# Prologue split of weights and context rebalanced over the scalar, vector and GpSimd engines, with the first gate/up matmul group moved ahead of the last batch's tail

A Trainium2 kernel in raw Bass, reviewed for correctness before it was run.

## The reference

~~~python
import numpy as np
import jax
import jax.numpy as jnp
def _softmax(x, axis=-1):
    return jax.nn.softmax(x, axis=axis)
def _gelu(x):
    return jax.nn.gelu(x, approximate=True)
def _silu(x):
    return jax.nn.silu(x)
def _sigmoid(x):
    return jax.nn.sigmoid(x)
def _layernorm(x, axis=-1, eps=1e-05):
    m = jnp.mean(x, axis=axis, keepdims=True)
    v = jnp.var(x, axis=axis, keepdims=True)
    return (x - m) / jnp.sqrt(v + eps)
def _scatter_add(tgt, idx, src, axis=0):
    return tgt.at[idx].add(src)
def _segment_sum(src, seg, n):
    return jax.ops.segment_sum(src, seg, n)
kernel_name = 'mk_xattn_ffn_d1_seqx_r4_00b82a'
def setup_inputs(seed: int=0):
    np.random.seed(seed)
    _w = jnp.asarray
    def _rec_inputs():
        import jax
        import jax.numpy as jnp
        _rk = jax.random.key(seed)
        x = -0.0003929 + 0.9999 * jax.random.normal(jax.random.fold_in(_rk, 1), (8, 100, 512), jnp.float32)
        _lenS = 100 - jax.random.randint(jax.random.fold_in(_rk, 7), (8,), 0, max(1, 100 // 4) + 1, jnp.int32)
        _lenS2 = 361 - jax.random.randint(jax.random.fold_in(_rk, 8), (8,), 0, max(1, 361 // 4) + 1, jnp.int32)
        _ctx_2048P = jax.random.normal(jax.random.fold_in(_rk, 11), (8, 16, 512), jnp.float32)
        _ctx_2048c = jax.random.dirichlet(jax.random.fold_in(_rk, 511), 0.3 * jnp.ones((16,), jnp.float32), (8, 361))
        _ctx_2048t = jnp.einsum('bsk,bkd->bsd', _ctx_2048c, _ctx_2048P)
        _ctx_2048t = _ctx_2048t * jax.lax.rsqrt(jnp.mean(jnp.square(_ctx_2048t)) + 1e-12) * 0.953939
        ctx_2048 = -0.000514642 + 1.00011 * (_ctx_2048t + 0.3 * jax.random.normal(jax.random.fold_in(_rk, 611), (8, 361, 512), jnp.float32))
        return (x, ctx_2048)
    x, ctx_2048 = _rec_inputs()
    def _L0_xattn_setup():
        import jax, jax.numpy as jnp
        import numpy as np
        DIM = 512
        NHEADS = 32
        HEAD_DIM = DIM // NHEADS
        EPS = 1e-06
        def _rmsnorm(t):
            return t * jax.lax.rsqrt(jnp.mean(t * t, axis=-1, keepdims=True) + EPS)
        key = jax.random.key(seed)
        kx, kc, kq, kk, kv = jax.random.split(key, 5)
        x = jax.random.normal(kx, (2, 1024, DIM), dtype=jnp.float32)
        context = jax.random.normal(kc, (2, 128, DIM), dtype=jnp.float32)
        std = 0.02
        Wq = jax.random.normal(kq, (DIM, DIM), dtype=jnp.float32) * std
        Wk = jax.random.normal(kk, (DIM, DIM), dtype=jnp.float32) * std
        Wv = jax.random.normal(kv, (DIM, DIM), dtype=jnp.float32) * std
        return {'x': x, 'context': context, 'Wq': Wq, 'Wk': Wk, 'Wv': Wv}
    _L0_xattn_all = _L0_xattn_setup()
    _L0_xattn_in = {k: v for k, v in _L0_xattn_all.items() if k in ('Wq', 'Wk', 'Wv')}
    del _L0_xattn_all
    def _L0_ffn_setup():
        import jax, jax.numpy as jnp
        import numpy as np
        B, S, D = (2, 512, 512)
        MOE_D = 352
        E = 16
        K = 6
        ALPHA = 0.001
        def _moe_forward(x, gate_w, w_gate, w_up, w_down):
            b, s, d = x.shape
            T = b * s
            h = x.reshape(T, d)
            logits = h @ gate_w.T
            scores = jax.nn.softmax(logits.astype(jnp.float32), axis=-1)
            topk_w, topk_idx = jax.lax.top_k(scores, K)
            cw = jnp.zeros((T, E), jnp.float32)
            cw = cw.at[jnp.arange(T)[:, None], topk_idx].add(topk_w)
            y = jnp.zeros((T, d), x.dtype)
            for e in range(E):
                g = h @ w_gate[e].T
                u = h @ w_up[e].T
                out = jax.nn.silu(g) * u @ w_down[e].T
                y = y + cw[:, e:e + 1].astype(x.dtype) * out
            counts = jnp.sum(jax.nn.one_hot(topk_idx.reshape(b, s * K), E, dtype=jnp.float32), axis=1)
            ce = counts * (E / (s * K))
            scores_bse = scores.reshape(b, s, E)
            aux = jnp.mean(jnp.sum(ce * scores_bse.mean(axis=1), axis=1)) * ALPHA
            return (y.reshape(b, s, d), aux)
        key = jax.random.key(seed)
        ks = jax.random.split(key, 5)
        sd = 1.0 / np.sqrt(D)
        sm = 1.0 / np.sqrt(MOE_D)
        return {'x': jax.random.normal(ks[0], (B, S, D), jnp.float32), 'gate_w': jax.random.normal(ks[1], (E, D), jnp.float32) * sd, 'w_gate': jax.random.normal(ks[2], (E, MOE_D, D), jnp.float32) * sd, 'w_up': jax.random.normal(ks[3], (E, MOE_D, D), jnp.float32) * sd, 'w_down': jax.random.normal(ks[4], (E, D, MOE_D), jnp.float32) * sm}
    _L0_ffn_all = _L0_ffn_setup()
    _L0_ffn_in = {k: v for k, v in _L0_ffn_all.items() if k in ('gate_w', 'w_gate', 'w_up', 'w_down')}
    del _L0_ffn_all
    return {'x': x, 'ctx_2048': ctx_2048, 'L0_xattn_Wq': _L0_xattn_in['Wq'], 'L0_xattn_Wk': _L0_xattn_in['Wk'], 'L0_xattn_Wv': _L0_xattn_in['Wv'], 'L0_ffn_gate_w': _L0_ffn_in['gate_w'], 'L0_ffn_w_gate': _L0_ffn_in['w_gate'], 'L0_ffn_w_up': _L0_ffn_in['w_up'], 'L0_ffn_w_down': _L0_ffn_in['w_down']}
def reference(x, ctx_2048, L0_xattn_Wq, L0_xattn_Wk, L0_xattn_Wv, L0_ffn_gate_w, L0_ffn_w_gate, L0_ffn_w_up, L0_ffn_w_down):
    import jax
    import jax.numpy as jnp
    def _L0_xattn_ref(x, context, Wq, Wk, Wv):
        import jax, jax.numpy as jnp
        import numpy as np
        DIM = 512
        NHEADS = 32
        HEAD_DIM = DIM // NHEADS
        EPS = 1e-06
        def _rmsnorm(t):
            return t * jax.lax.rsqrt(jnp.mean(t * t, axis=-1, keepdims=True) + EPS)
        b, n, _ = x.shape
        m = context.shape[1]
        q = x @ Wq.T
        k_raw = context @ Wk.T
        v_raw = context @ Wv.T
        q = q.reshape(b, n, NHEADS, HEAD_DIM).transpose(0, 2, 1, 3)
        kv = jnp.concatenate([k_raw, v_raw], axis=-1)
        kv = kv.reshape(b, m, NHEADS, HEAD_DIM, 2)
        k = kv[..., 0].transpose(0, 2, 1, 3)
        v = kv[..., 1].transpose(0, 2, 1, 3)
        q = _rmsnorm(q)
        k = _rmsnorm(k)
        scale = HEAD_DIM ** (-0.5)
        scores = jnp.einsum('bhnd,bhmd->bhnm', q, k) * scale
        attn = jax.nn.softmax(scores, axis=-1)
        out = jnp.einsum('bhnm,bhmd->bhnd', attn, v)
        return out.transpose(0, 2, 1, 3).reshape(b, n, NHEADS * HEAD_DIM)
    def _L0_ffn_ref(x, gate_w, w_gate, w_up, w_down):
        import jax, jax.numpy as jnp
        import numpy as np
        B, S, D = (2, 512, 512)
        MOE_D = 352
        E = 16
        K = 6
        ALPHA = 0.001
        def _moe_forward(x, gate_w, w_gate, w_up, w_down):
            b, s, d = x.shape
            T = b * s
            h = x.reshape(T, d)
            logits = h @ gate_w.T
            scores = jax.nn.softmax(logits.astype(jnp.float32), axis=-1)
            topk_w, topk_idx = jax.lax.top_k(scores, K)
            cw = jnp.zeros((T, E), jnp.float32)
            cw = cw.at[jnp.arange(T)[:, None], topk_idx].add(topk_w)
            y = jnp.zeros((T, d), x.dtype)
            for e in range(E):
                g = h @ w_gate[e].T
                u = h @ w_up[e].T
                out = jax.nn.silu(g) * u @ w_down[e].T
                y = y + cw[:, e:e + 1].astype(x.dtype) * out
            counts = jnp.sum(jax.nn.one_hot(topk_idx.reshape(b, s * K), E, dtype=jnp.float32), axis=1)
            ce = counts * (E / (s * K))
            scores_bse = scores.reshape(b, s, E)
            aux = jnp.mean(jnp.sum(ce * scores_bse.mean(axis=1), axis=1)) * ALPHA
            return (y.reshape(b, s, d), aux)
        y, _aux = _moe_forward(x, gate_w, w_gate, w_up, w_down)
        return y
    x = x + _L0_xattn_ref(_layernorm(x, axis=-1), ctx_2048, L0_xattn_Wq, L0_xattn_Wk, L0_xattn_Wv)
    x = x + _L0_ffn_ref(_layernorm(x, axis=-1), L0_ffn_gate_w, L0_ffn_w_gate, L0_ffn_w_up, L0_ffn_w_down)
    return x
_drawn_inputs = setup_inputs
def setup_inputs(seed=0):
    import zlib
    import numpy as np
    out = dict(_drawn_inputs(seed))
    spreads = {}
    factors = {}
    for name, (base, spread) in spreads.items():
        noise = np.random.default_rng([zlib.crc32(name.encode()), seed]).standard_normal(out[name].shape)
        drawn = base * np.exp(spread * noise) if base else spread * noise
        out[name] = jnp.asarray(drawn.astype(out[name].dtype))
    for name, factor in factors.items():
        out[name] = (out[name] * factor).astype(out[name].dtype)
    return out
~~~

## The kernel before

This version passed the check below.

Parts that the change does not touch are left out, as marked.

~~~python
import math
from contextlib import ExitStack
import concourse.bass as bass
from concourse import mybir
F32 = mybir.dt.float32
F32R = mybir.dt.float32r
F16 = mybir.dt.float16
ALU = mybir.AluOpType
ACT = mybir.ActivationFunctionType
AX = mybir.AxisListType
P = 128
LN_EPS = 1e-5
RMS_EPS = 1e-6
TOP_K = 6
GUESS_SCALE = -0.5 * math.log(2.0) / 2 ** 23
GUESS_BIAS = 0.5 * math.log(2.0) * (127 - 0.043)
def xattn_moe_program(nc, x, ctx_t, w_kvq, gate_t, w_moe, eye, out_t):
    B, N, D = x.shape
    _, _, KT, M = ctx_t.shape
    E = gate_t.shape[2]
    TILES = w_moe.shape[0]
    FE = TILES * P // E
    H = 32
    HD = D // H
    HV = HD + 1
    T = B * N
    NH = T // 2
    CT = 2 * P
    MT = [(0, P), (P, P), (2 * P, M - 2 * P)]
    PAIRS = H // 2
    HG = 4
    GH = H // HG
    UNITS = HG * len(MT)
    KQ = 4
    TR = 9
    PER = 11
    EPER = PER * P // FE
    ITER = TILES // PER
    assert PER * P == EPER * FE and ITER * PER == TILES and D == KT * P and T == 2 * NH
    GROUPS = [(0, 4), (4, 8), (8, 11)]
    HSLOT = [0, 1, 2, 3, 4, 5, 6, 7, 1, 2, 3]
    WR = 4
    CASES = [(0, 0), (0, 1), (1, 0)]
    scratch = nc.dram_tensor("combine_scratch", (E, T), F32, kind="Internal").ap()
    with ExitStack() as ctx:
        def sem(name):
            return ctx.enter_context(nc.semaphore(name))
        def tensors(stack):
            return (lambda name, shape, dt=F32: stack.enter_context(nc.sbuf_tensor(name, shape, dt)),
                    lambda name, shape, dt=F32: stack.enter_context(nc.psum_tensor(name, shape, dt)))
# ... lines 51 to 80 left out
        ss = sb("ss", [P, KQ, H])
        ms, guess = sb("ms", [P, 2, H]), sb("guess", [P, 2, H])
        nt = [sb(f"nt{i}", [P, 2, H]) for i in range(4)]
        rinv = sb("rinv", [P, KQ, H])
# ... lines 85 to 110 left out
        raw_dn = [sb(f"raw_dn{i}", [P, D]) for i in range(WR)]
        gu_parts = [[sb(f"gu_hi{i}", [P, 2, KT, P], F32R), sb(f"gu_lo{i}", [P, 2, KT, P], F32R)] for i in range(WR)]
        dn_parts = [[sb(f"dn_hi{i}", [P, D], F32R), sb(f"dn_lo{i}", [P, D], F32R)] for i in range(8)]
        a_parts = [[sb(f"a_hi{i}", [P, T], F32R), sb(f"a_lo{i}", [P, T], F32R)] for i in range(8)]
        cw_b = [sb(f"cw_b{i}", [P, T]) for i in range(EPER)]
        act_g = [sb(f"act_g{i}", [P, NH]) for i in range(2)]
        act_u = [sb(f"act_u{i}", [P, NH]) for i in range(2)]
        act_f = [sb(f"act_f{i}", [P, NH]) for i in range(2)]
        g_bank = ps("g_bank", [P, 2, 512])
        u_bank = ps("u_bank", [P, 2, 512])
        y_bank = ps("y_bank", [P, 4, 512])
        eye_in, gate_in = sem("eye_in"), sem("gate_in")
        w_in = [sem(f"w_in{i}") for i in range(3)]
        ctx_in, x_in, xres_in = sem("ctx_in"), sem("x_in"), sem("xres_in")
        consts = sem("consts")
        id16_made = sem("id16_made")
        w_hi_made, w_lo_made = sem("w_hi_made"), sem("w_lo_made")
        c_hi_made, c_lo_made = sem("c_hi_made"), sem("c_lo_made")
        bn_x, var_x, rstd_x, xn_made = sem("bn_x"), sem("var_x"), sem("rstd_x"), sem("xn_made")
        xt_made, x_hi_made, x_lo_made = sem("xt_made"), sem("x_hi_made"), sem("x_lo_made")
        kq_done, v_done = sem("kq_done"), sem("v_done")
        sq_made, ss_made, raw_copied = sem("sq_made"), sem("ss_made"), sem("raw_copied")
        ms_made, guess_made, newton, rinv_made = sem("ms_made"), sem("guess_made"), sem("newton"), sem("rinv_made")
        kn_made, p_hi_made, p_lo_made = sem("kn_made"), sem("p_hi_made"), sem("p_lo_made")
        v_copied = sem("v_copied")
        tr_done, tr_used = sem("tr_done"), sem("tr_used")
        scores_done, probs_made, pv_done, o_normed = sem("scores_done"), sem("probs_made"), sem("pv_done"), sem("o_normed")
        o_inv_made, x1_made = sem("o_inv_made"), sem("x1_made")
        bn_h, var_h, rstd_h, hn_made = sem("bn_h"), sem("var_h"), sem("rstd_h"), sem("hn_made")
        ht_done, ht_made, h_hi_made, h_lo_made = sem("ht_done"), sem("ht_made"), sem("h_hi_made"), sem("h_lo_made")
        x1t_done, x1t_made = sem("x1t_done"), sem("x1t_made")
        lg_done, lg_made, negm_made, pexp_made = sem("lg_done"), sem("lg_made"), sem("negm_made"), sem("pexp_made")
# ... lines 143 to 153 left out
        def wait(eng, semaphore, value):
            if not isinstance(value, int) or value > 0:
                eng.wait_ge(semaphore, value)
        def carry_wait():
# ... lines 158 to 182 left out
        ITEM = [(0, MT[0][1]), (0, MT[1][1]), (0, MT[2][1]), (1, N)]
        LAST_TR = [3, 5, 7, 9]
# ... lines 185 to 197 left out
        def _(sp):
            sp.dma_start(w_raw[:, 0, :, :], w_kvq[:, 0, :, :]).then_inc(w_in[0], 16)
            sp.dma_start(c_raw[:, :, :], ctx_t[0]).then_inc(ctx_in, 16)
            for j in range(1, 3):
                sp.dma_start(w_raw[:, j, :, :], w_kvq[:, j, :, :]).then_inc(w_in[j], 16)
            sp.dma_start(id32[:, :], eye).then_inc(eye_in, 16)
            sp.dma_start(xin[:, :], x[0]).then_inc(x_in, 16)
            sp.dma_start(gate_w[:, :, :], gate_t).then_inc(gate_in, 16)
            with sp.Fori(1, B) as n:
                sp.wait_ge(c_hi_made, n * 2)
                sp.wait_ge(c_lo_made, n * 2)
                sp.dma_start(c_raw[:, :, :], ctx_t[bass.ds(n, 1)].rearrange("o p k m -> (o p) k m")).then_inc(ctx_in, 16)
                sp.wait_ge(xn_made, n)
                sp.dma_start(xin[:, :], x[bass.ds(n, 1)].rearrange("o t d -> (o t) d")).then_inc(x_in, 16)
# ... lines 212 to 249 left out
            sp.wait_ge(out_written, 16 * 2 * KT)
        @block.gpsimd
        def _(pool):
            pool.dma_start(xres[:, :], x[0]).then_inc(xres_in, 16)
            nc.gpsimd.memset(minus_half[:, :], -0.5).then_inc(consts, 1)
            nc.gpsimd.memset(guess_bias[:, :], GUESS_BIAS).then_inc(consts, 1)
            nc.gpsimd.memset(ln_eps[:, :], LN_EPS).then_inc(consts, 1)
            nc.gpsimd.memset(ss[:, :, :], 1.0).then_inc(consts, 1)
            for i in range(2):
                nc.gpsimd.memset(q_blk[i][:, :, :], 0.0).then_inc(consts, 1)
                nc.gpsimd.memset(v_ext[i][:, :, :, :], 1.0).then_inc(consts, 1)
            nc.gpsimd.memset(sc_ext[:, E:E + 1], -1.0).then_inc(consts, 1)
            nc.gpsimd.memset(sc_ext[:, E + 1:E + 2], -2.0).then_inc(consts, 1)
            nc.gpsimd.memset(top_s[:, TOP_K:TOP_K + 1], -1.0).then_inc(consts, 1)
            nc.gpsimd.memset(top_s[:, TOP_K + 1:8], -2.0).then_inc(consts, 1)
            pool.wait_ge(consts, 3)
            def normed(n, i):
                rows = ITEM[i][1]
                pool.wait_ge(raw_copied, KQ * n + (i + 1))
                pool.wait_ge(rinv_made, n * 2 + (i // 2 + 1))
                wait(pool, p_hi_made, KQ * n + (i - 1))
                wait(pool, p_lo_made, KQ * n + (i - 1))
                nc.gpsimd.tensor_tensor(kn[i % 2][0:rows, :].rearrange("p (h d) -> p h d", d=HD),
                                        k_raw[i][0:rows, :].rearrange("p (h d) -> p h d", d=HD),
                                        rinv[0:rows, i, :].unsqueeze(2).broadcast_to([rows, H, HD]), ALU.mult).then_inc(kn_made, 1)
            def layer_scale(t, mv, out, var_made, stat_made, scale_made):
                pool.wait_ge(stat_made, (t + 1) * 2)
                nc.gpsimd.tensor_tensor(out[:, 0:1], mv[:, 1:2], ln_eps[0:N, :], ALU.add).then_inc(var_made, 1)
                pool.wait_ge(var_made, t + 1)
                nc.gpsimd.tensor_tensor(out[:, 1:2], out[:, 0:1], minus_half[0:N, 0:1], ALU.pow).then_inc(scale_made, 1)
            def one(b, par, n, c, m):
                if c is not None:
                    layer_scale(c, mv_h, rstd_hb, var_h, bn_h, rstd_h)
                    pool.wait_ge(x1_made, c + 1)
                    nc.gpsimd.dma_start(xres[:, :], x[bass.ds(c + 1, 1)].rearrange("o t d -> (o t) d")).then_inc(xres_in, 16)
                if n is not None:
                    normed(n, 2)
                    normed(n, 3)
                if m is not None:
                    layer_scale(m, mv_x, rstd_xb, var_x, bn_x, rstd_x)
                    normed(m, 0)
                    normed(m, 1)
            layer_scale(0, mv_x, rstd_xb, var_x, bn_x, rstd_x)
            normed(0, 0)
            normed(0, 1)
            batches(pool, one)
            layer_scale(B - 1, mv_h, rstd_hb, var_h, bn_h, rstd_h)
        @block.scalar
        def _(act):
            def split_w(j):
                act.wait_ge(w_in[j], 16)
                nc.scalar.activation(w_parts[0][:, j, :, :], w_raw[:, j, :, :], ACT.Copy).then_inc(w_hi_made, 1)
            def exps(b, j):
                rows = MT[j % 3][1]
                act.wait_ge(scores_done, b * UNITS + (j + 1))
                wait(act, pv_done, b * UNITS + (j - 1))
                nc.scalar.activation(probs[j % 2][0:rows, :].rearrange("p (a t) -> p a t", a=2),
                                     s_bank[0:rows, :, 0:4 * N], ACT.Exp, scale=float(HD) ** -0.5).then_inc(probs_made, 1)
            def squares(n, i):
                rows = ITEM[i][1]
                act.wait_ge(kq_done, KQ * n + (i + 1))
                wait(act, ss_made, KQ * n + (i - 1))
                nc.scalar.activation(sq[i % 2][0:rows, :], kq_bank[0:rows, i % 2, :], ACT.Square,
                                     scale=float(HD) ** -0.5).then_inc(sq_made, 1)
                wait(act, kn_made, KQ * (n - 1) + (i + 1))
                nc.scalar.activation(k_raw[i][0:rows, :], kq_bank[0:rows, i % 2, :], ACT.Copy).then_inc(raw_copied, 1)
            def rsqrt_guess(n, r):
                act.wait_ge(ms_made, n * 2 + (r + 1))
                nc.scalar.activation(guess[:, :, :], ms[:, :, :].bitcast(mybir.dt.int32), ACT.Exp, scale=GUESS_SCALE,
                                     bias=guess_bias[:, :]).then_inc(guess_made, 1)
            def part_hi(n, i):
                step, rows = ITEM[i]
                act.wait_ge(kn_made, KQ * n + (i + 1))
                wait(act, tr_done, parts_free(n, i))
                src = kn[i % 2][0:rows, :].rearrange("p (h d) -> p h d", d=HD).unsqueeze(2).broadcast_to([rows, H, 2, HD])
                dst = stack4[i % 2][0:rows, :, 0:4:2, :] if step else stack4[i % 2][0:rows, :, 0:2, :]
                nc.scalar.activation(dst, src, ACT.Copy).then_inc(p_hi_made, 1)
            def copy_v(n, mt, par):
                rows = MT[mt][1]
                act.wait_ge(v_done, n * 3 + (mt + 1))
                wait(act, pv_done, (n - 1) * UNITS)
                if isinstance(n, int):
                    act.wait_ge(consts, 8)
                nc.scalar.activation(v_ext[par][0:rows, mt, :, 0:HD], v_bank[0:rows, :].rearrange("p (h d) -> p h d", d=HD),
                                     ACT.Copy).then_inc(v_copied, 1)
            def q_block(n, r, par):
                act.wait_ge(tr_done, n * TR + (8 + r))
                wait(act, scores_done, (n - 1) * UNITS)
                src = tr_bank[:, :].rearrange("p (a t) -> p a t", a=8)
                for h in range(2):
                    last = nc.scalar.activation(q_blk[par][64 * h:64 * h + 64, 8 * r:8 * r + 8, h * N:(h + 1) * N],
                                                src[64 * h:64 * h + 64, :, 0:N], ACT.Copy)
                last.then_inc(tr_used, 1)
            def context_hi(m, r):
                act.wait_ge(ctx_in, (m + 1) * 16)
                wait(act, v_done, (m - 1) * 3 + (2 + r))
                wait(act, kq_done, (m - 1) * KQ + (2 + r))
                cols = slice(CT, M) if r else slice(0, CT)
                nc.scalar.activation(c_parts[0][:, :, cols], c_raw[:, :, cols], ACT.Copy).then_inc(c_hi_made, 1)
            def one(b, par, n, c, m):
                q = 1 - par
                for j in range(UNITS):
                    if b is not None:
                        exps(b, j)
                    if n is not None:
                        if j == 0:
                            part_hi(n, 0)
                            act.wait_ge(xt_made, n + 1)
                            wait(act, kq_done, n * KQ)
                            nc.scalar.activation(x_parts[0][:, :, :], xt[:, :, :], ACT.Copy).then_inc(x_hi_made, 1)
                            squares(n, 2)
                        if j == 1:
# ... lines 362 to 376 left out
                        if j == 9:
                            q_block(n, 1, q)
                    if m is not None:
                        if j == 5:
                            context_hi(m, 0)
                        if j == 7:
                            context_hi(m, 1)
                        if j == 8:
                            squares(m, 0)
                        if j == 10:
                            squares(m, 1)
                        if j == 11:
                            rsqrt_guess(m, 0)
                    if c is not None:
                        tail(c, j)
            def tail(c, j):
                if j == 4:
                    act.wait_ge(ht_made, c + 1)
                    nc.scalar.activation(h_parts[0][:, :, bass.ds(c * N, N)], ht[:, :, :], ACT.Copy).then_inc(h_hi_made, 1)
                if j == 8:
                    act.wait_ge(negm_made, c + 1)
                    nc.scalar.activation(pexp[:, :], lg[:, :], ACT.Exp, bias=neg_m[:, :],
                                         accum_out=pinv[:, 0:1]).then_inc(pexp_made, 1)
            act.wait_ge(consts, 2)
            split_w(0)
            context_hi(0, 0)
            context_hi(0, 1)
            split_w(1)
            squares(0, 0)
            squares(0, 1)
            split_w(2)
            rsqrt_guess(0, 0)
            batches(act, one)
            def split_gu(i, p):
                act.wait_ge(gu_in[p % WR], loads(i, p) * 16)
                nc.scalar.activation(gu_parts[p % WR][0][:, :, :, :].rearrange("p a k f -> p (a k f)"),
                                     raw_gu[p % WR][:, :], ACT.Copy).then_inc(gu_hi_made, 1)
            split_gu(0, 0)
            split_gu(0, 1)
            for j in range(UNITS):
                tail(B - 1, j)
            act.wait_ge(cw_made, B)
            def silu(t, half):
                act.wait_ge(g_done, t * 2 + (half + 1))
                wait(act, gu_mult, t * 2 + (half - 1))
                nc.scalar.activation(act_g[half][:, :], g_bank[:, half, 0:NH], ACT.Silu).then_inc(silu_made, 1)
            def tile(i, p):
                t = i * PER + p
                if p + 2 < PER or not isinstance(i, int) or i < ITER - 1:
                    split_gu(i + (p + 2) // PER, (p + 2) % PER)
                for half in range(2):
                    silu(t, half)
                    act.wait_ge(af_made, t * 2 + (half + 1))
                    nc.scalar.activation(a_parts[HSLOT[p]][0][:, half * NH:(half + 1) * NH], act_f[half][:, :],
                                         ACT.Copy).then_inc(a_hi_made, 1)
                act.wait_ge(dn_in[p % WR], loads(i, p) * 16)
                nc.scalar.activation(dn_parts[HSLOT[p]][0][:, :], raw_dn[p % WR][:, :], ACT.Copy).then_inc(dn_hi_made, 1)
            hidden_tiles(act, tile, lambda i, g: None)
        @block.vector
        def _(dve):
            def split_w(j):
                dve.wait_ge(w_hi_made, j + 1)
                nc.vector.tensor_tensor(w_parts[1][:, j, :, :], w_raw[:, j, :, :], w_parts[0][:, j, :, :].bitcast(F32),
                                        ALU.subtract).then_inc(w_lo_made, 1)
            def sums(n, i):
                rows = ITEM[i][1]
                dve.wait_ge(sq_made, KQ * n + (i + 1))
                if isinstance(n, int):
                    dve.wait_ge(consts, 4)
                nc.vector.tensor_reduce(ss[0:rows, i, :], sq[i % 2][0:rows, :].rearrange("p (h d) -> p h d", d=HD),
                                        AX.X, ALU.add).then_inc(ss_made, 1)
            def variances(n, r):
                dve.wait_ge(ss_made, KQ * n + 2 * (r + 1))
                nc.vector.tensor_scalar(ms[:, :, :], ss[:, 2 * r:2 * r + 2, :], RMS_EPS, None, ALU.add).then_inc(ms_made, 1)
            def rsqrt(n, r):
                dve.wait_ge(guess_made, n * 2 + (r + 1))
                wait(dve, kn_made, KQ * (n - 1) + 2 * (r + 1))
                t = (n * 2 + r) * 5
                y = guess
                for k, out in enumerate((nt[3], rinv)):
                    nc.vector.scalar_tensor_tensor(nt[0][:, :, :], ms[:, :, :], -0.5, y[:, :, :], ALU.mult, ALU.mult).then_inc(newton, 1)
                    dve.wait_ge(newton, t + (3 * k + 1))
                    nc.vector.tensor_tensor(nt[1][:, :, :], nt[0][:, :, :], y[:, :, :], ALU.mult).then_inc(newton, 1)
                    dve.wait_ge(newton, t + (3 * k + 2))
                    last = nc.vector.scalar_tensor_tensor(out[:, :, :] if k == 0 else rinv[:, 2 * r:2 * r + 2, :],
                                                          nt[1][:, :, :], 1.5, y[:, :, :], ALU.add, ALU.mult)
                    if k == 0:
# ... lines 464 to 467 left out
            def part_lo(n, i):
                q, rows = ITEM[i]
                dve.wait_ge(p_hi_made, KQ * n + (i + 1))
                src = kn[i % 2][0:rows, :].rearrange("p (h d) -> p h d", d=HD).unsqueeze(2).broadcast_to([rows, H, 2, HD])
                hi = stack4[i % 2][0:rows, :, 0:4:2, :] if q else stack4[i % 2][0:rows, :, 0:2, :]
                lo = stack4[i % 2][0:rows, :, 1:4:2, :] if q else stack4[i % 2][0:rows, :, 2:4, :]
                nc.vector.tensor_tensor(lo, src, hi, ALU.subtract).then_inc(p_lo_made, 1)
            def k_block(n, mt, r, par, which):
                r0, rows = MT[mt]
                dve.wait_ge(tr_done, n * TR + which)
                wait(dve, scores_done, (n - 1) * UNITS)
                nc.vector.tensor_copy(k_t[par][:, 8 * r:8 * r + 8, r0:r0 + rows],
                                      tr_bank[:, :].rearrange("p (a t) -> p a t", a=8)[:, :, 0:rows]).then_inc(tr_used, 1)
            def o_norm(b, g, par):
                dve.wait_ge(pv_done, b * UNITS + 3 * (g + 1))
                acc = o_bank[0:N, g % 2, 0:GH * HV].rearrange("p (h v) -> p h v", v=HV)
                wait(dve, o_normed, b * HG + (g - 1))
# ... lines 485 to 523 left out
            def prepare(n, j, q):
# ... lines 525 to 530 left out
                if j == 1:
                    dve.wait_ge(x_hi_made, n + 1)
                    nc.vector.tensor_tensor(x_parts[1][:, :, :], xt[:, :, :], x_parts[0][:, :, :].bitcast(F32),
                                            ALU.subtract).then_inc(x_lo_made, 1)
                    k_block(n, 0, 0, q, 2)
                    part_lo(n, 1)
# ... lines 537 to 552 left out
            def context_lo(m, r):
                dve.wait_ge(c_hi_made, m * 2 + (1 + r))
                cols = slice(CT, M) if r else slice(0, CT)
                nc.vector.tensor_tensor(c_parts[1][:, :, cols], c_raw[:, :, cols], c_parts[0][:, :, cols].bitcast(F32),
                                        ALU.subtract).then_inc(c_lo_made, 1)
            def x_stats(m):
                dve.wait_ge(x_in, (m + 1) * 16)
                layer_stats(m, xin[:, :], stats_x, mv_x, bn_x)
            def x_normed(m):
                dve.wait_ge(rstd_x, m + 1)
                nc.vector.tensor_scalar(xn[:, :], xin[:, :], mv_x[:, 0:1], rstd_xb[:, 1:2],
                                        ALU.subtract, ALU.mult).then_inc(xn_made, 1)
            def tail(c, j, par):
                if j == 0:
                    o_norm(c, 3, par)
# ... lines 568 to 572 left out
                if j == 1:
                    dve.wait_ge(rstd_h, c + 1)
                    nc.vector.tensor_scalar(hn[:, :], x1[par][:, :], mv_h[:, 0:1], rstd_hb[:, 1:2],
                                            ALU.subtract, ALU.mult).then_inc(hn_made, 1)
                if j == 3:
                    dve.wait_ge(ht_done, c + 1)
                    nc.vector.tensor_copy(ht[:, :, :].rearrange("p k t -> p (k t)"), v_bank[:, 0:KT * N]).then_inc(ht_made, 1)
                if j == 4:
                    dve.wait_ge(h_hi_made, c + 1)
                    nc.vector.tensor_tensor(h_parts[1][:, :, bass.ds(c * N, N)], ht[:, :, :],
                                            h_parts[0][:, :, bass.ds(c * N, N)].bitcast(F32), ALU.subtract).then_inc(h_lo_made, 1)
                if j == 5:
                    dve.wait_ge(x1t_done, c + 1)
# ... lines 586 to 595 left out
                if j == 8:
# ... lines 597 to 599 left out
                    nc.vector.tensor_scalar(sc_ext[:, 0:E], pexp[:, :], pinv[:, 1:2], None, ALU.mult).then_inc(gate_step, 1)
                    dve.wait_ge(gate_step, c * 5 + 3)
                    dve.wait_ge(consts, 12)
                    carry_wait()
                    nc.vector.max(top_l[:, :], sc_ext[:, 0:E]).then_inc(gate_step, 1)
                    dve.wait_ge(gate_step, c * 5 + 4)
                    nc.vector.tensor_copy(top_s[:, 0:TOP_K], top_l[:, 0:TOP_K]).then_inc(gate_step, 1)
                    dve.wait_ge(gate_step, c * 5 + 5)
                    carry_wait()
                    nc.vector.match_replace(rest[:, :], top_s[:, :], sc_ext[:, :], 0.0).then_inc(rest_made, 1)
                    dve.wait_ge(rest_made, c + 1)
                    nc.vector.tensor_tensor(cw[:, :], sc_ext[:, 0:E], rest[:, 0:E], ALU.subtract).then_inc(cw_made, 1)
                if j == 11:
                    dve.wait_ge(cwt_done, c + 1)
                    nc.vector.tensor_copy(cw_t[:, bass.ds(c * N, N)], v_bank[0:E, 0:N]).then_inc(cwt_made, 1)
            split_w(0)
            context_lo(0, 0)
            context_lo(0, 1)
            split_w(1)
            x_stats(0)
            x_normed(0)
            sums(0, 0)
            sums(0, 1)
            variances(0, 0)
            rsqrt(0, 0)
            split_w(2)
            dve.wait_ge(eye_in, 16)
            nc.vector.tensor_copy(id16[:, :], id32[:, :]).then_inc(id16_made, 1)
            batches(dve, one)
            def split_gu(i, p):
                dve.wait_ge(gu_hi_made, i * PER + (p + 1))
                nc.vector.tensor_tensor(gu_parts[p % WR][1][:, :, :, :].rearrange("p a k f -> p (a k f)"), raw_gu[p % WR][:, :],
                                        gu_parts[p % WR][0][:, :, :, :].rearrange("p a k f -> p (a k f)").bitcast(F32),
                                        ALU.subtract).then_inc(gu_lo_made, 1)
            split_gu(0, 0)
            split_gu(0, 1)
            for j in range(UNITS):
                tail(B - 1, j, 1)
            def tile(i, p):
                t = i * PER + p
                if p + 2 < PER or not isinstance(i, int) or i < ITER - 1:
                    split_gu(i + (p + 2) // PER, (p + 2) % PER)
                for half in range(2):
# ... lines 643 to 656 left out
                    nc.vector.tensor_tensor(a[1][:, cols], act_f[half][:, :], a[0][:, cols].bitcast(F32),
                                            ALU.subtract).then_inc(a_lo_made, 1)
                dve.wait_ge(dn_hi_made, t + 1)
                d = dn_parts[HSLOT[p]]
                nc.vector.tensor_tensor(d[1][:, :], raw_dn[p % WR][:, :], d[0][:, :].bitcast(F32),
                                        ALU.subtract).then_inc(dn_lo_made, 1)
            def add_group(i, g):
                for idx in range(2 * KT):
# ... lines 665 to 667 left out
                    y = y_sum[:, dt, half * NH:(half + 1) * NH]
                    nc.vector.tensor_tensor(y, y, y_bank[:, idx % 4, 0:NH], ALU.add).then_inc(y_added, 1)
            hidden_tiles(dve, tile, add_group)
        @block.tensor
        def _(pe):
            def project(out, rows, lhs, w, col):
                for k in range(KT):
                    for s, (a, b) in enumerate(CASES):
                        last = nc.tensor.matmul(out, lhs[a][:, k, col:col + rows], w_parts[b][:, w, k, :],
                                                start=(k == 0 and s == 0), stop=(k == KT - 1 and s == 2))
                return last
            def project_k(n, mt, i):
                if mt == 0 or mt == 2:
                    pe.wait_ge(c_hi_made, n * 2 + (1 if mt == 0 else 2))
                    pe.wait_ge(c_lo_made, n * 2 + (1 if mt == 0 else 2))
                    pe.wait_ge(w_lo_made, 1)
                wait(pe, raw_copied, KQ * n + (i - 1))
                project(kq_bank[0:MT[mt][1], i % 2, :], MT[mt][1], c_parts, 0, MT[mt][0]).then_inc(kq_done, 1)
            def project_q(n):
                pe.wait_ge(x_hi_made, n + 1)
                pe.wait_ge(x_lo_made, n + 1)
                pe.wait_ge(w_lo_made, 3)
                wait(pe, raw_copied, KQ * n + 2)
                project(kq_bank[0:N, 1, :], N, x_parts, 2, 0).then_inc(kq_done, 1)
            def project_v(n, mt):
                pe.wait_ge(w_lo_made, 2)
                project(v_bank[0:MT[mt][1], :], MT[mt][1], c_parts, 1, MT[mt][0]).then_inc(v_done, 1)
            def bank_free(n, which):
                if which == 1:
                    pe.wait_ge(xt_made, n + 1)
                else:
                    wait(pe, tr_used, n * (TR - 1) + max(which - 1, 0))
            def stack_transposes(n, i, r, which):
                rows = ITEM[i][1]
                pe.wait_ge(id16_made, 1)
                pe.wait_ge(p_lo_made, KQ * n + (i + 1))
                bank_free(n, which)
                for a in range(8):
                    pair = stack4[i % 2][0:rows, 2 * (8 * r + a):2 * (8 * r + a) + 2, :, :].rearrange("p h s d -> p (h s d)")
                    last = nc.tensor.transpose(tr_bank[:, a * P:a * P + rows], pair, id16[0:rows, 0:rows])
                last.then_inc(tr_done, 1)
            def scores(b, j, par):
                g, mt = j // 3, j % 3
                r0, rows = MT[mt]
                wait(pe, probs_made, b * UNITS + j)
                if j == 0:
                    pe.wait_ge(tr_used, (b + 1) * (TR - 1))
# ... lines 715 to 720 left out
            def values(b, j, par):
                g, mt = j // 3, j % 3
                rows = MT[mt][1]
                pe.wait_ge(probs_made, b * UNITS + (j + 1))
                if j == 0:
                    pe.wait_ge(v_copied, (b + 1) * 3)
                if mt == 0:
                    wait(pe, o_normed, b * HG + (g - 1))
                for h in range(GH):
                    last = nc.tensor.matmul(o_bank[0:N, g % 2, h * HV:(h + 1) * HV], probs[j % 2][0:rows, h * N:(h + 1) * N],
                                            v_ext[par][0:rows, mt, g * GH + h, :], start=(mt == 0 and h == 0), stop=(mt == 2),
                                            skip_group_check=True)
                last.then_inc(pv_done, 1)
            def one(b, par, n, c, m):
                q = 1 - par
                for j in range(UNITS):
                    if b is not None:
                        scores(b, j, par)
                    if c is not None and j == 0:
                        values(c, UNITS - 1, q)
                    if n is not None:
# ... lines 742 to 769 left out
                        if j == 6:
                            stack_transposes(n, 2, 0, 5)
                            if c is not None:
                                pe.wait_ge(x1t_made, c + 1)
                            project_v(n, 2)
# ... lines 775 to 779 left out
                        if j == 9:
                            stack_transposes(n, 3, 1, 8)
                    if m is not None:
                        if j == 8:
                            project_k(m, 0, 0)
                        if j == 10:
                            project_k(m, 1, 1)
                    if c is not None:
                        tail(c, j, q)
                    if b is not None and j > 0:
                        values(b, j - 1, par)
            def tail(c, j, par):
                if j == 3:
                    pe.wait_ge(hn_made, c + 1)
# ... lines 794 to 800 left out
                    last.then_inc(x1t_done, 1)
                if j == 7:
                    pe.wait_ge(x1t_made, c + 1)
                    pe.wait_ge(gate_in, 16)
                    for k in range(KT):
                        last = nc.tensor.matmul(v_bank[0:N, 0:E], ht[:, k, :], gate_w[:, k, :], start=(k == 0), stop=(k == KT - 1))
                    last.then_inc(lg_done, 1)
                if j == 11:
                    pe.wait_ge(lg_made, c + 1)
                    pe.wait_ge(cw_made, c + 1)
                    nc.tensor.transpose(v_bank[0:E, 0:N], cw[:, :], id32[0:N, 0:N]).then_inc(cwt_done, 1)
            project_k(0, 0, 0)
            project_k(0, 1, 1)
            batches(pe, one)
            values(B - 1, UNITS - 1, 1)
            for j in range(UNITS - 1):
                tail(B - 1, j, 1)
            pe.wait_ge(h_hi_made, B)
            pe.wait_ge(h_lo_made, B)
            def gate_up(i, p, half):
                t = i * PER + p
                pe.wait_ge(gu_lo_made, t + 1)
                w = gu_parts[p % WR]
                for s, (bank, freed, done) in enumerate(((g_bank, silu_made, g_done), (u_bank, gu_mult, u_done))):
                    wait(pe, freed, t * 2 + (half - 1))
                    for k in range(KT):
                        for m, (a, b) in enumerate(CASES):
                            last = nc.tensor.matmul(bank[:, half, 0:NH], w[a][:, s, k, :], h_parts[b][:, k, half * NH:(half + 1) * NH],
                                                    start=(k == 0 and m == 0), stop=(k == KT - 1 and m == 2))
                    last.then_inc(done, 1)
            def tile(i, p):
                gate_up(i, p, 0)
                if isinstance(i, int) and i == 0 and p == 0:
                    tail(B - 1, UNITS - 1, 1)
                gate_up(i, p, 1)
            def down(i, g):
                first, end = GROUPS[g]
                t_end = i * PER + end
                pe.wait_ge(a_lo_made, t_end * 2)
                pe.wait_ge(dn_lo_made, t_end)
                for idx in range(2 * KT):
                    dt, half = idx // 2, idx % 2
                    if idx >= 4:
                        pe.wait_ge(y_added, i * (6 * KT) + (2 * KT * g + idx - 3))
                    for p in range(first, end):
                        for m, (a, b) in enumerate(CASES):
                            last = nc.tensor.matmul(y_bank[:, idx % 4, 0:NH], dn_parts[HSLOT[p]][a][:, dt * P:(dt + 1) * P],
                                                    a_parts[HSLOT[p]][b][:, half * NH:(half + 1) * NH],
                                                    start=(p == first and m == 0), stop=(p == end - 1 and m == 2))
                    last.then_inc(y_done, 1)
            hidden_tiles(pe, tile, down)
def kernel(x, ctx_2048, L0_xattn_Wq, L0_xattn_Wk, L0_xattn_Wv, L0_ffn_gate_w, L0_ffn_w_gate, L0_ffn_w_up, L0_ffn_w_down):
# ... lines 853 to 855 left out
    B, N, D = x.shape
    M = ctx_2048.shape[1]
    E, F, _ = L0_ffn_w_gate.shape
    KT, TILES = D // P, E * F // P
# ... lines 860 to 874 left out
    aps = [nc.dram_tensor(name, a.shape, mybir.dt.from_np(a.dtype), kind="ExternalInput").ap() for name, a in ins.items()]
    out = nc.dram_tensor("out_t", (KT, P, B * N), F32, kind="ExternalOutput").ap()
# ... lines 877 to 880 left out
~~~

## The change

The change shortens the start of the kernel and fills a PE gap between attention and the expert phase. A one-column Exp loads the activation table while the first DMAs are in flight. The first weight is split in halves, the first context block's high part moves to the vector engine, and the query weight's low part moves to GpSimd with one `w_lo_made` semaphore per weight. On the PE, `gate_up(0, 0, 0)`, which needs only the first four batches' columns, is issued before the last batch's tail.

~~~diff
--- before.py
+++ after.py
@@ -122,10 +122,10 @@
         eye_in, gate_in = sem("eye_in"), sem("gate_in")
         w_in = [sem(f"w_in{i}") for i in range(3)]
         ctx_in, x_in, xres_in = sem("ctx_in"), sem("x_in"), sem("xres_in")
         consts = sem("consts")
-        id16_made = sem("id16_made")
-        w_hi_made, w_lo_made = sem("w_hi_made"), sem("w_lo_made")
+        id16_made, table_loaded = sem("id16_made"), sem("table_loaded")
+        w_hi_made, w_lo_made = sem("w_hi_made"), [sem(f"w_lo_made{i}") for i in range(3)]
         c_hi_made, c_lo_made = sem("c_hi_made"), sem("c_lo_made")
         bn_x, var_x, rstd_x, xn_made = sem("bn_x"), sem("var_x"), sem("rstd_x"), sem("xn_made")
         xt_made, x_hi_made, x_lo_made = sem("xt_made"), sem("x_hi_made"), sem("x_lo_made")
         kq_done, v_done = sem("kq_done"), sem("v_done")
@@ -289,17 +289,27 @@
                     layer_scale(m, mv_x, rstd_xb, var_x, bn_x, rstd_x)
                     normed(m, 0)
                     normed(m, 1)
             layer_scale(0, mv_x, rstd_xb, var_x, bn_x, rstd_x)
+            pool.wait_ge(w_hi_made, 4)
+            nc.gpsimd.tensor_tensor(w_parts[1][:, 2, :, :], w_raw[:, 2, :, :], w_parts[0][:, 2, :, :].bitcast(F32),
+                                    ALU.subtract).then_inc(w_lo_made[2], 1)
             normed(0, 0)
             normed(0, 1)
             batches(pool, one)
             layer_scale(B - 1, mv_h, rstd_hb, var_h, bn_h, rstd_h)
         @block.scalar
         def _(act):
+            act.wait_ge(consts, 2)
+            nc.scalar.activation(guess[:, 0, 0:1], guess_bias[:, :], ACT.Exp).then_inc(table_loaded, 1)
+            act.wait_ge(table_loaded, 1)
             def split_w(j):
                 act.wait_ge(w_in[j], 16)
-                nc.scalar.activation(w_parts[0][:, j, :, :], w_raw[:, j, :, :], ACT.Copy).then_inc(w_hi_made, 1)
+                if j > 0:
+                    nc.scalar.activation(w_parts[0][:, j, :, :], w_raw[:, j, :, :], ACT.Copy).then_inc(w_hi_made, 1)
+                else:
+                    for k in (0, 2):
+                        nc.scalar.activation(w_parts[0][:, j, k:k + 2, :], w_raw[:, j, k:k + 2, :], ACT.Copy).then_inc(w_hi_made, 1)
             def exps(b, j):
                 rows = MT[j % 3][1]
                 act.wait_ge(scores_done, b * UNITS + (j + 1))
                 wait(act, pv_done, b * UNITS + (j - 1))
@@ -396,16 +406,14 @@
                 if j == 8:
                     act.wait_ge(negm_made, c + 1)
                     nc.scalar.activation(pexp[:, :], lg[:, :], ACT.Exp, bias=neg_m[:, :],
                                          accum_out=pinv[:, 0:1]).then_inc(pexp_made, 1)
-            act.wait_ge(consts, 2)
             split_w(0)
-            context_hi(0, 0)
+            split_w(1)
             context_hi(0, 1)
-            split_w(1)
+            split_w(2)
             squares(0, 0)
             squares(0, 1)
-            split_w(2)
             rsqrt_guess(0, 0)
             batches(act, one)
             def split_gu(i, p):
                 act.wait_ge(gu_in[p % WR], loads(i, p) * 16)
@@ -433,12 +441,12 @@
                 nc.scalar.activation(dn_parts[HSLOT[p]][0][:, :], raw_dn[p % WR][:, :], ACT.Copy).then_inc(dn_hi_made, 1)
             hidden_tiles(act, tile, lambda i, g: None)
         @block.vector
         def _(dve):
-            def split_w(j):
-                dve.wait_ge(w_hi_made, j + 1)
-                nc.vector.tensor_tensor(w_parts[1][:, j, :, :], w_raw[:, j, :, :], w_parts[0][:, j, :, :].bitcast(F32),
-                                        ALU.subtract).then_inc(w_lo_made, 1)
+            def split_w(j, k0, k1):
+                dve.wait_ge(w_hi_made, 1 + k0 // 2 if j == 0 else j + 2)
+                nc.vector.tensor_tensor(w_parts[1][:, j, k0:k1, :], w_raw[:, j, k0:k1, :], w_parts[0][:, j, k0:k1, :].bitcast(F32),
+                                        ALU.subtract).then_inc(w_lo_made[j], 1)
             def sums(n, i):
                 rows = ITEM[i][1]
                 dve.wait_ge(sq_made, KQ * n + (i + 1))
                 if isinstance(n, int):
@@ -611,19 +619,21 @@
                     nc.vector.tensor_tensor(cw[:, :], sc_ext[:, 0:E], rest[:, 0:E], ALU.subtract).then_inc(cw_made, 1)
                 if j == 11:
                     dve.wait_ge(cwt_done, c + 1)
                     nc.vector.tensor_copy(cw_t[:, bass.ds(c * N, N)], v_bank[0:E, 0:N]).then_inc(cwt_made, 1)
-            split_w(0)
+            dve.wait_ge(ctx_in, 16)
+            nc.vector.tensor_copy(c_parts[0][:, :, 0:CT], c_raw[:, :, 0:CT]).then_inc(c_hi_made, 1)
             context_lo(0, 0)
+            split_w(0, 0, 2)
+            split_w(0, 2, KT)
             context_lo(0, 1)
-            split_w(1)
+            split_w(1, 0, KT)
             x_stats(0)
             x_normed(0)
             sums(0, 0)
             sums(0, 1)
             variances(0, 0)
             rsqrt(0, 0)
-            split_w(2)
             dve.wait_ge(eye_in, 16)
             nc.vector.tensor_copy(id16[:, :], id32[:, :]).then_inc(id16_made, 1)
             batches(dve, one)
             def split_gu(i, p):
@@ -679,19 +689,19 @@
             def project_k(n, mt, i):
                 if mt == 0 or mt == 2:
                     pe.wait_ge(c_hi_made, n * 2 + (1 if mt == 0 else 2))
                     pe.wait_ge(c_lo_made, n * 2 + (1 if mt == 0 else 2))
-                    pe.wait_ge(w_lo_made, 1)
+                    pe.wait_ge(w_lo_made[0], 2)
                 wait(pe, raw_copied, KQ * n + (i - 1))
                 project(kq_bank[0:MT[mt][1], i % 2, :], MT[mt][1], c_parts, 0, MT[mt][0]).then_inc(kq_done, 1)
             def project_q(n):
                 pe.wait_ge(x_hi_made, n + 1)
                 pe.wait_ge(x_lo_made, n + 1)
-                pe.wait_ge(w_lo_made, 3)
+                pe.wait_ge(w_lo_made[2], 1)
                 wait(pe, raw_copied, KQ * n + 2)
                 project(kq_bank[0:N, 1, :], N, x_parts, 2, 0).then_inc(kq_done, 1)
             def project_v(n, mt):
-                pe.wait_ge(w_lo_made, 2)
+                pe.wait_ge(w_lo_made[1], 1)
                 project(v_bank[0:MT[mt][1], :], MT[mt][1], c_parts, 1, MT[mt][0]).then_inc(v_done, 1)
             def bank_free(n, which):
                 if which == 1:
                     pe.wait_ge(xt_made, n + 1)
@@ -812,12 +822,8 @@
             project_k(0, 0, 0)
             project_k(0, 1, 1)
             batches(pe, one)
             values(B - 1, UNITS - 1, 1)
-            for j in range(UNITS - 1):
-                tail(B - 1, j, 1)
-            pe.wait_ge(h_hi_made, B)
-            pe.wait_ge(h_lo_made, B)
             def gate_up(i, p, half):
                 t = i * PER + p
                 pe.wait_ge(gu_lo_made, t + 1)
                 w = gu_parts[p % WR]
@@ -827,11 +833,18 @@
                         for m, (a, b) in enumerate(CASES):
                             last = nc.tensor.matmul(bank[:, half, 0:NH], w[a][:, s, k, :], h_parts[b][:, k, half * NH:(half + 1) * NH],
                                                     start=(k == 0 and m == 0), stop=(k == KT - 1 and m == 2))
                     last.then_inc(done, 1)
+            pe.wait_ge(probs_made, B * UNITS)
+            gate_up(0, 0, 0)
+            for j in range(UNITS - 1):
+                tail(B - 1, j, 1)
+            pe.wait_ge(h_hi_made, B)
+            pe.wait_ge(h_lo_made, B)
             def tile(i, p):
-                gate_up(i, p, 0)
-                if isinstance(i, int) and i == 0 and p == 0:
+                if not (isinstance(i, int) and i == 0 and p == 0):
+                    gate_up(i, p, 0)
+                else:
                     tail(B - 1, UNITS - 1, 1)
                 gate_up(i, p, 1)
             def down(i, g):
                 first, end = GROUPS[g]
~~~

## The check

The check is the build for the chip, then a run in the instruction-level simulator with its race detector on. The run must end, and the outputs must be finite and agree with the reference within bounds. The ways it can end:

A. it passes
B. a data race: two accesses to the same memory (SBUF, PSUM or DRAM) that nothing orders, a PSUM bank conflict among them
C. a semaphore race: a wait that different increments can meet, or an increment or clear that is not ordered with a wait and can change what the wait sees
D. deadlock or hang: instructions wait on each other for ever, whether the build finds the cycle, the simulator stops, or the run times out
E. NaN or inf turns up in an output or on the way
F. wrong values: finite, but they differ from the reference by more than the check allows
G. a read of memory that was never written or still holds another tile's data, or an access out of bounds
H. the build refuses the kernel: no space, an operand or instruction that the hardware rules do not allow, or a check of the builder such as low-precision accumulation
I. the chip stops the program with an error

## The review, before the run

**`c_hi_made` in the prologue (least trusted).** Before, both increments for batch 0 came from ACT in program order: `context_hi(0, 0)`, then `context_hi(0, 1)`. Now the first block is made on DVE by `nc.vector.tensor_copy(c_parts[0][:, :, 0:CT], ...).then_inc(c_hi_made, 1)`. ACT still runs `context_hi(0, 1)`, which adds 1 to the same semaphore.

Nothing orders the two. DVE waits only for `ctx_in`. ACT waits for `w_in[0]`, `w_in[1]` and `ctx_in`; its `v_done` and `kq_done` waits are zero or negative at m = 0 and are skipped.

DVE then runs `context_lo(0, 0)`, whose wait is `c_hi_made >= 0*2 + 1 = 1`. Either increment can meet that wait. If ACT's lands first, the subtract reads `c_parts[0][:, :, 0:CT]` while DVE's own copy may be unfinished. The Trainium skill's "VectorE: DVE Perf Modes" states that the engine's drain does not make such a read after write safe.

PE's `project_k(0, 0, 0)` has the same ambiguous wait of 1. The data it guards is covered through `c_lo_made` and `w_lo_made[0]`, but the subtract behind `c_lo_made` rests on the doubtful DVE wait.

By likely timing the DVE copy wins, because ACT must first finish `split_w(0)` and `split_w(1)` and the latter needs a later DMA. That is timing, not order. Waits of 2 (`context_lo(0, 1)`, `project_k(0, 2, ...)`, SP's reload) need both increments and are sound. For m ≥ 1 both increments are ACT's again.

**`w_hi_made`, `w_lo_made`.** ACT is the only producer of `w_hi_made`: values 1, 2 for j = 0, then 3, then 4. DVE waits 1, 2, 3 and Pool waits 4, which match. `w_lo_made[0]` reaches 2 and `[1]` reaches 1, both from DVE. `[2]` reaches 1 from Pool. The PE waits match, and each list entry has one producer.

**Table load.** The Exp reads `guess_bias` after `consts >= 2`. It writes exp(44.0), about 1.3e19, which is finite. `table_loaded` orders it before `rsqrt_guess` overwrites all of `guess`. DVE reads only after `guess_made`.

**Pool's subtract.** It waits for ACT's `split_w(2)`, which depends only on DMAs and earlier ACT work. `normed(0, 0)` comes later, so there is no cycle. All operands are in SBUF.

**Early `gate_up(0, 0, 0)`: operands.** T = 800 and NH = 400, so half 0 is batches 0 to 3. PE has already passed `x1t_made` for c = 0 to 6. On DVE that follows `h_lo` of the same batch, which itself waited for `h_hi_made`. The columns are therefore ready. `q_block`, which increments only on its last activation, shows the kernel already relies on in-order completion.

**Early `gate_up(0, 0, 0)`: banks.** `g_bank`, `u_bank` and `y_bank` take all eight banks, so they reuse the attention phase's. `gu_lo_made >= 1` follows everything in DVE's `batches` and, through `gu_hi_made`, everything in ACT's. Only the tail's accesses remain: `v_bank` and `o_norm(B-1, 3)` on `o_bank[:, 1]`.

The old order already put `tail(B-1, 11)` on `v_bank` between the two halves, so `v_bank` cannot be one of the gate/up banks. `o_bank[:, 1]` would meet half 0 only if that two-bank tensor began at an odd bank. The hidden allocation makes this a small remaining doubt. The added `probs_made` wait repeats one in `values(B-1, 11)`.

**Deadlock.** DVE and ACT run `split_gu(0, 0)` before their own last tail, so the moved group does not wait for PE's tail. The `freed` waits evaluate to −1 and are skipped. `tile(0, 0)` skips the repeated half, so `g_done` and `u_done` keep their counts.

**Numerics.** The products and their accumulation order are unchanged. Only the engines that round or subtract differ.

The new single-producer `w_lo_made` list avoids exactly the hazard that `c_hi_made` now has. A detector that works by ordering rather than observed timing should report it at the start of the run.

A 0.18, B 0.10, C 0.65, D 0.01, E 0.01, F 0.02, G 0.01, H 0.02, I 0.00

Forecast: C

## The result

The version failed with a semaphore race.

~~~text
SemaphoreRace: Activation (I-678) increments semaphore 115:c_hi_made from 1 to 2 and is not ordered after DVE (I-1932)'s wait for it >= 1, which can be met by DVE (I-1930) (incremented it to 1) and also by this update: on hardware the wait may pass after either.
~~~

## The repair

A later version passed the same check. Against the failing version:

~~~diff
--- before.py
+++ after.py
@@ -403,18 +403,19 @@
                 if j == 4:
                     act.wait_ge(ht_made, c + 1)
                     nc.scalar.activation(h_parts[0][:, :, bass.ds(c * N, N)], ht[:, :, :], ACT.Copy).then_inc(h_hi_made, 1)
                 if j == 8:
                     act.wait_ge(negm_made, c + 1)
                     nc.scalar.activation(pexp[:, :], lg[:, :], ACT.Exp, bias=neg_m[:, :],
                                          accum_out=pinv[:, 0:1]).then_inc(pexp_made, 1)
             split_w(0)
             split_w(1)
+            act.wait_ge(c_lo_made, 1)
             context_hi(0, 1)
             split_w(2)
             squares(0, 0)
             squares(0, 1)
             rsqrt_guess(0, 0)
             batches(act, one)
             def split_gu(i, p):
                 act.wait_ge(gu_in[p % WR], loads(i, p) * 16)
                 nc.scalar.activation(gu_parts[p % WR][0][:, :, :, :].rearrange("p a k f -> p (a k f)"),
~~~

## Why

**The fault.** The change gave `c_hi_made` a second producer for batch 0. DVE now opens with

`nc.vector.tensor_copy(c_parts[0][:, :, 0:CT], c_raw[:, :, 0:CT]).then_inc(c_hi_made, 1)`

and ACT keeps `context_hi(0, 1)`, which ends in `.then_inc(c_hi_made, 1)`. In the version before, both increments came from ACT, in program order.

The next DVE step is `context_lo(0, 0)`. Its wait is `dve.wait_ge(c_hi_made, m * 2 + (1 + r))`, which is 1 for m = 0 and r = 0. DVE's copy is held by `ctx_in` alone. ACT's copy is held by `w_in[0]`, `w_in[1]`, `ctx_in` and earlier ACT work. No path leads from DVE's increment to ACT's, so a wait for 1 can be met by either.

**How the message comes about.** In the simulated run DVE incremented first, from 0 to 1 (I-1930), and that increment can meet its wait for 1 (I-1932). ACT then took the semaphore "from 1 to 2" (I-678). The second increment of batch 0 can only be `context_hi(0, 1)`. The tool found that update not ordered after the wait, so on hardware "the wait may pass after either". The timing in the run was the harmless one, and the report is about missing order.

If ACT came first, the subtract in `context_lo(0, 0)` would start on ACT's count while DVE's copy into `c_parts[0][:, :, 0:CT]` might be unfinished. That copy is the data the subtract reads.

**The repair.** One line decides it: `act.wait_ge(c_lo_made, 1)` before `context_hi(0, 1)`. The first increment of `c_lo_made` comes from `context_lo(0, 0)`, after its own wait on `c_hi_made`. The order is now DVE copy, count 1, DVE's wait, subtract, `c_lo_made` = 1, ACT copy, count 2. Value 1 always means DVE's block and value 2 means both.

This cures the fault, because the ambiguous order can no longer occur. It also covers the wait for 1 in `project_k(0, 0, 0)` on PE: any value of at least 1 now implies DVE's increment. The new wait closes no cycle, since `context_lo(0, 0)` needs nothing from ACT.

**What has nothing to do with it.** The repair leaves everything else in the change as it was, and the version passed. That clears the split `w_lo_made` list, the early Exp, Pool's subtract and the earlier `gate_up(0, 0, 0)` of any fault that this check sees.

**Not settled.** No run shows ACT's increment arriving first, nor what values the kernel would then give. The cost of holding ACT back until the subtract ends is not shown. A separate semaphore for DVE's block should also remove the ambiguity (not run).

## On a chip

It could do harm: if ACT's increment lands before DVE's copy is complete, the subtract may read old bytes of `c_parts[0]` and give wrong low parts with no error. The Trainium skill's "VectorE: DVE Perf Modes" reports stale reads between two consecutive DVE operations with no semaphore, but ACT's increment is unlikely to come first. By "DMA: Bandwidth & Descriptors" an SDMA engine's semaphore write lands after that engine's earlier writes. The context and the second weight both span 128 partitions on one queue and so use all 16 engines, so the context should land no later than that weight. ACT then still has 4 × 512 = 2048 elements per partition of `split_w(1)` and 4 × 105 = 420 of its own block to copy, against DVE's 4 × 256 = 1024. That is timing, not order, and no chip run shows the harm happening.

## The review in hindsight

The forecast was right, and so was the cause. The deciding step was to list the producers of `c_hi_made` after the change and put the lowest wait beside them: "Either increment can meet that wait." The tool names the same increments and the same wait. The review also separated this from the waits of 2, which need both increments, and from m ≥ 1, where ACT is again the only producer.

One argument holds but rests on more than it states: "By likely timing the DVE copy wins, because ACT must first finish `split_w(0)` and `split_w(1)` and the latter needs a later DMA." This takes the context to land before the second weight because SP issues it first. Issue order alone does not fix completion order; here both transfers use all 16 SDMA engines of one queue, and each engine's semaphore write lands after its earlier writes, which supports the step. The review did say that this is timing, not order, so the forecast did not rest on it.

The remaining doubt about `o_bank` and the first gate/up group was fair with the allocation lines left out. The repaired version keeps that order and passes.

## What to carry to other kernels

When work moves from one engine to another, list every increment of its semaphore again. A count that was safe with one producer in program order can become ambiguous once two engines add to it with nothing ordering their increments, so check every wait below the full total.

Two remedies to consider are one semaphore per producer, as each entry of `w_lo_made` has here, and a wait that puts the second producer's increment after the first one's, as the repair does. Either way, check each wait on the semaphore again. A producer that waits on its own earlier output is exposed as well, since another engine's increment can release it too soon.
